# A change to a kernel

A Trainium2 kernel in raw Bass. Each change is traced through the code before it is run; then its result is given, and at the end why.

## The inputs

From the reference program:

~~~python
kernel_name = 'mk_sandwich_d4_jaxref_r8_647c21'
~~~

The reference program's inputs, by name, type and shape:

~~~text
L0_attn_x: float32 [8, 256, 128]
L0_attn_W_qk: float32 [128, 128]
L0_attn_W_v: float32 [128, 128]
L0_attn_alibi_slope: float32 [1]
L0_ffn_Wr: float32 [8, 128]
L0_ffn_br: float32 [8]
L0_ffn_W1: float32 [8, 512, 128]
L0_ffn_b1: float32 [8, 512]
L0_ffn_W2: float32 [8, 128, 512]
L0_ffn_b2: float32 [8, 128]
L0_ffn_ln_w: float32 [128]
L0_ffn_ln_b: float32 [128]
L1_attn_W_qkv: float32 [384, 128]
L1_attn_W_proj: float32 [128, 128]
L1_attn_b_proj: float32 [128]
L1_attn_ln_gamma: float32 [128]
L1_attn_ln_beta: float32 [128]
L1_attn_spatial_centers: float32 [128, 2]
L1_ffn_router_w: float32 [8, 128]
L1_ffn_router_bias: float32 [8]
L1_ffn_sw1: float32 [128, 256]
L1_ffn_sw3: float32 [128, 256]
L1_ffn_sw2: float32 [256, 128]
L1_ffn_ew1: float32 [8, 128, 128]
L1_ffn_ew2: float32 [8, 128, 128]
L2_attn_Wq: float32 [128, 128]
L2_attn_bq: float32 [128]
L2_attn_Wk: float32 [128, 128]
L2_attn_bk: float32 [128]
L2_attn_Wv: float32 [128, 128]
L2_attn_bv: float32 [128]
L2_attn_Wo: float32 [128, 128]
L2_attn_bo: float32 [128]
L2_ffn_shared_up: float32 [1, 128, 512]
L2_ffn_shared_down: float32 [1, 512, 128]
L2_ffn_routed_up: float32 [8, 128, 512]
L2_ffn_routed_down: float32 [8, 512, 128]
L2_ffn_router_w: float32 [128, 8]
L3_attn_W_in: float32 [128, 512]
L3_attn_conv_w: float32 [256, 4]
L3_attn_conv_b: float32 [256]
L3_attn_W_x: float32 [256, 129]
L3_attn_A_log: float32 [256, 64]
L3_attn_dt_bias: float32 [256]
L3_attn_D: float32 [256]
L3_attn_W_out: float32 [256, 128]
L3_ffn_Wr: float32 [128, 8]
L3_ffn_br: float32 [8]
L3_ffn_W1: float32 [8, 128, 512]
L3_ffn_b1: float32 [8, 512]
L3_ffn_W2: float32 [8, 512, 128]
L3_ffn_b2: float32 [8, 128]
~~~

## The kernel

This version passes the check below. Parts that the changes do not touch are left out, as marked.

~~~python
from contextlib import ExitStack
import numpy as np
import concourse.bass as bass
from concourse import mybir
ALU = mybir.AluOpType
ACT = mybir.ActivationFunctionType
F32 = mybir.dt.float32
BF16 = mybir.dt.bfloat16
AX_X = mybir.AxisListType.X
P = 128
D = 128
SEQ = 256
NSEQ = 8
GT = 512
GROUPS = NSEQ * SEQ // GT
TILES = GT // P
PAIR = GT // SEQ
HEADS = 16
HD = D // HEADS
QUAD = 32
HG = HEADS // 4
PARTS = 3
BLOCK = PARTS * HD
PRODUCTS = PARTS * BLOCK
E = 8
# ... lines 26 to 40 left out
EARLY = 15
ARENA = 193600
# ... lines 43 to 49 stand in the diff
    "pos_b": 176640, "a1_bias3": 178176, "a1_last3": 178960, "a1_one3": 179232, "ones_row": 179488,
    "a3_wc": 180288, "a3_wz": 184384, "a3_wx": 185408, "a3_skip": 186464, "a3_dtb": 187488,
# ... lines 52 to 59 left out
class Steps:
    def __init__(self, engine, sem, g, per):
        self.engine, self.sem, self.g, self.per, self.n = engine, sem, g, per, 0
    def __call__(self, instruction):
        instruction.then_inc(self.sem, 1)
        self.n += 1
        self.engine.wait_ge(self.sem, self.g * self.per + self.n)
    def close(self, missing=0):
        assert self.n + missing == self.per, f"{self.n} linked steps, {self.per} stated"
# ... lines 69 to 71 left out
SPLIT = 2 * (PARTS - 1)
TOP2 = 11
STEPS = {
    "a0": HEAD + PAIR + 1 + TILES + TAIL,
    "f0": HEAD + 1 + TOP2 + 5 + 1 + NORM + 2 + TAIL,
    "a1": 1 + HEAD + SPLIT + NORM + 2 + PAIR * SPLIT + TILES + 1 + TAIL,
    "f1": HEAD + 3 + TOP2 + 11 + TAIL,
    "a2": HEAD + SPLIT + PAIR * SPLIT + TILES + TAIL,
    "f2": HEAD + 1 + 3 + TOP2 + 2 + TAIL,
    "a3": HEAD,
    "f3": HEAD + 1 + TOP2 + 5 + 1 + TAIL,
}
def build(nc, t, out):
    ctx = ExitStack()
    with ctx:
        def sb(name, shape, dt=F32):
            return ctx.enter_context(nc.sbuf_tensor(name, shape, dt))
        def sem(name):
            return ctx.enter_context(nc.semaphore(name))
        bank = ctx.enter_context(nc.psum_tensor("bank", [P, 8, 512], F32))
        arena = sb("arena", [P, ARENA // 4])
        def at(name, shape, dt=F32, skip=0):
            size = 2 if dt == BF16 else 4
            n = size
            for d in shape[1:]:
                n *= d
            lo = PLACE[name] + skip
            assert lo % 4 == 0 and lo + n <= ARENA, name
            a = arena[0:shape[0], lo // 4:(lo + n + 3) // 4]
            if dt == BF16:
                a = a.bitcast(BF16)[:, 0:n // 2]
            names = "abcdef"[:len(shape) - 1]
            if len(shape) > 2:
                a = a.rearrange(f"p ({' '.join(names)}) -> p {' '.join(names)}", **dict(zip(names, shape[1:])))
            return a
        stream = sb("stream", [P, GROUPS * TILES, D])
# ... lines 108 to 113 stand in the diff
        var_eps = sb("var_eps", [P, TILES])
        rstd = sb("rstd", [P, TILES])
        minus_half = sb("minus_half", [P, TILES])
        ident = sb("ident", [P, P])
# ... lines 118 to 121 left out
        hidden_room = at("hidden_room", [P, 8 * GT])
        rooms_ab = [at(f"rooms_{n}", [P, 8 * GT]) for n in range(2)]
        rooms = [at(f"room{n}", [P, 4 * GT]) for n in range(2)]
        rooms += [r[:, n * 4 * GT:(n + 1) * 4 * GT] for r in rooms_ab for n in range(2)]
        room_s = at("room_s", [P, 2 * GT])
        w = {}
        for name, shape, dt in [
# ... lines 129 to 143 left out
            ("f2_up", [P, (1 + E) * 512], F32), ("f2_down", [P, (1 + E) * 512], F32),
# ... lines 145 to 148 left out
        w["a0_rel"], w["a0_mask"] = rooms[2][:, 0:3 * P], rooms[2][:, 3 * P:6 * P]
        w["a2_pos"] = rooms[3][0:HEADS, 0:SEQ]
        w["a1_across"], w["a1_inside"], a1_dist = (rooms[5][:, 2 * BW * n:2 * BW * (n + 1)].rearrange("p (a c) -> p a c", a=2)
                                                   for n in range(3))
        a1_dy = rooms[5][:, 6 * BW:7 * BW]
        loaded = {k: sem(f"loaded_{k}") for k in ("x", "const", "a0", "f0", "a1", "f1", "a2", "f2", "a3", "f3")}
        setup = sem("setup")
        pool_setup = sem("pool_setup")
        act_setup = sem("act_setup")
        head_var = sem("head_var")
        head_rstd = sem("head_rstd")
        var_ready = sem("var_ready")
        rstd_ready = sem("rstd_ready")
        normed_ready = sem("normed_ready")
        xt_ready = sem("xt_ready")
        normed_t_ready = sem("normed_t_ready")
        stored = sem("stored")
        blocks = ("a0", "f0", "a1", "f1", "a2", "f2", "a3", "f3")
        steps = {k: sem(f"steps_{k}") for k in blocks}
# ... lines 168 to 173 stand in the diff
            return norms_before[k] + g * norms_per[k] + i + 1
        def past_outputs(engine, k, g):
            engine.wait_ge(var_ready, norm_no(k, g, 0) - 1)
        def unit_no(k, g):
            return GROUPS * blocks.index(k) + g
        def following(g):
            return (g + 1) % GROUPS
        def moments(dve, rows, eps, link, done):
# ... lines 182 to 188 left out
            dve.tensor_scalar(mean[:, :, 0], total, 0.5, None, ALU.mult)
            dve.tensor_scalar(inner, inner, 1.0 / D, eps, ALU.mult, ALU.add)
            link(dve.scalar_tensor_tensor(outer, apart, 0.25, apart, ALU.mult, ALU.mult))
            dve.tensor_tensor(var_eps[:, :], inner, outer, ALU.add).then_inc(done, 1)
        def stream_tile(g, i):
# ... lines 194 to 218 stand in the diff
            for n in range(TILES):
                m = dve.tensor_scalar(y[:, n, :], source[:, n, :], mean[:, n, :], rstd[:, n:n + 1],
                                      ALU.subtract, ALU.mult)
            link(m)
        def norm_pool(pool, k, g, i):
            pool.wait_ge(var_ready, norm_no(k, g, i))
            pool.tensor_tensor(rstd[:, :], var_eps[:, :], minus_half[:, :], ALU.pow).then_inc(rstd_ready, 1)
# ... lines 226 to 229 left out
        a0 = {k: sem(f"a0_{k}") for k in ("q_psum", "q", "v_psum", "v", "s_psum", "s", "p", "pt_psum", "pt", "o_psum")}
        a0_room = hidden_room[:, 0:2 * GT + 9 * PAIR * P]
        a0_q = a0_room[:, 0:GT]
        a0_v = a0_room[:, GT:2 * GT].rearrange("p (t d) -> p t d", d=D)
        a0_s, a0_p, a0_pt = (a0_room[:, 2 * GT + n * 3 * PAIR * P:2 * GT + (n + 1) * 3 * PAIR * P]
                             .rearrange("p (b c) -> p b c", b=PAIR) for n in range(3))
        a0_bias = at("a0_bias", [P, 3 * P])
# ... lines 237 to 239 left out
        def a0_tensor(pe, g):
            pe.wait_ge(normed_t_ready, unit_no("a0", g) + 1)
            pe.matmul(bank[:, 0, :], w["a0_w"][:, 0:D], normed_t[:, :], start=True, stop=True).then_inc(a0["q_psum"], 1)
            for i in range(TILES):
                m = pe.matmul(bank[:, 1, i * D:(i + 1) * D], normed_t[:, i * P:(i + 1) * P], w["a0_w"][:, D:2 * D],
# ... lines 245 to 247 left out
            for b in range(PAIR):
                at = b * SEQ
                pe.matmul(bank[:, 2 + b, 0:P], a0_q[:, at:at + P], normed_t[:, at:at + P], start=True, stop=True)
                pe.matmul(bank[:, 2 + b, P:3 * P], a0_q[:, at + P:at + 2 * P], normed_t[:, at:at + 2 * P],
                          start=True, stop=True).then_inc(a0["s_psum"], 1)
            for b in range(PAIR):
                pe.wait_ge(a0["p"], (g * PAIR + b) * 2 + 2)
                for n in range(3):
                    m = pe.transpose(bank[:, 4 + b, n * P:(n + 1) * P], a0_p[:, b, n * P:(n + 1) * P], ident[:, :])
# ... lines 257 to 266 left out
        def a0_scalar(act, g):
            act.wait_ge(a0["q_psum"], g + 1)
            act.activation(a0_q[:, :], bank[:, 0, :], ACT.Copy, scale=float(D) ** -0.5).then_inc(a0["q"], 1)
# ... lines 270 to 275 left out
            for b in range(PAIR):
                act.wait_ge(a0["pt_psum"], g * PAIR + b + 1)
                act.activation(a0_pt[:, b, :], bank[:, 4 + b, 0:3 * P], ACT.Copy).then_inc(a0["pt"], 1)
            head_scalar(act, unit_no("a0", g) + 1, 7)
        def a0_vector(dve, g):
# ... lines 281 to 297 left out
            link.close()
        mh_room = room_s[:, :].rearrange("p (c t) -> p c t", c=2)
        mh_parts = at("mh_parts", [P, 2, PARTS, GT], BF16)
# ... lines 301 to 304 left out
        mh_v = rooms[0][:, :].rearrange("p (t h r) -> p t h r", t=TILES, h=HEADS)
# ... lines 306 to 308 left out
        pos_done = sem("pos_done")
        k_rows = sem("k_rows")
        max_f = at("max_f", [PARTS * HEADS, GT])
        max_b = at("max_b", [PARTS * HEADS, GT], BF16)
        mh_p = hidden_room[:, :].rearrange("p (j c) -> p j c", j=8)
        mh_ot = rooms[1][:, :].rearrange("p (n q) -> p n q", q=SEQ)
        ones_row = at("ones_row", [1, P])
        mh_rec = at("mh_rec", [P, TILES, HEADS])
        mh_on = hidden_room[:, 0:GT].rearrange("p (t h d) -> p t h d", t=TILES, h=HEADS)
        mh_ont = hidden_room[:, GT:2 * GT]
        q_scr = nc.dram_tensor("q_scr", [PARTS, HD, HEADS, GT], BF16).ap()
        k_scr = nc.dram_tensor("k_scr", [2 * PARTS - 1, HD, HEADS, GT], BF16).ap()
# ... lines 321 to 326 left out
        dy_sem = sem("dy_sem")
        MH_SEMS = ("q_psum", "q", "q_parts", "k_psum", "k", "k_round", "k_left", "v_psum", "v", "written", "stacked0", "stacked1",
                   "s_psum", "max", "max3", "maxt_psum", "max_parts", "max_rows", "st_psum",
                   "p", "ot_psum", "ot", "otb_psum", "on", "ont_psum", "ont", "proj", "proj_read")
        mh = {s: sem(f"mh_{s}") for s in MH_SEMS}
# ... lines 332 to 340 stand in the diff
            for c, (name, scale) in enumerate((("q", float(HD) ** -0.5), ("k", 1.0))):
                act.wait_ge(s[f"{name}_psum"], m0 + 1)
                if masked:
                    m = act.activation(mh_room[:, c, :], bank[:, banks[c], :], ACT.Identity, bias=w["a2_qkb"][:, c:c + 1],
                                       scale=scale)
                else:
                    m = act.activation(mh_room[:, c, :], bank[:, banks[c], :], ACT.Copy, scale=scale)
                m.then_inc(s[name], 1)
        def round_keys(act, k, g, part):
            m0 = mh_unit(k, g)
            if part == 0:
                act.wait_ge(mh["k"], m0 + 1)
            else:
                act.wait_ge(mh["k_left"], m0 * (PARTS - 1) + part)
            act.activation(mh_parts[:, 1, part, :], mh_room[:, 1, :], ACT.Copy).then_inc(mh["k_round"], 1)
        def split_queries(dve, k, g, link):
            dve.wait_ge(mh["q"], mh_unit(k, g) + 1)
            left = mh_room[:, 0, :]
            for part in range(PARTS - 1):
                link(dve.tensor_copy(mh_parts[:, 0, part, :], left))
                link(dve.tensor_tensor(left, left, mh_parts[:, 0, part, :], ALU.subtract))
            dve.tensor_copy(mh_parts[:, 0, PARTS - 1, :], left).then_inc(mh["q_parts"], 1)
        def row_chunk(pe, k, m, b, c):
            qt, h0, to = c // 8, 2 * (c % 8), bank[:, 6 + c % 2, :].rearrange("p (c k) -> p c k", c=2)
            rows, keys = slice(0, ROWS), P * (qt + 1) if k == "a2" else SEQ
            if c == 0:
                pe.wait_ge(mh[f"stacked{b}"], (m + 1) * 16 * 2 * PARTS)
            if c >= 2:
                pe.wait_ge(mh["max"], (m * PAIR + b) * CHUNKS + c - 1)
            for j in range(2):
                i = pe.matmul(to[:, j, 0:keys], q_stack[rows, h0 + j, b, qt * P:(qt + 1) * P], k_stack[rows, h0 + j, b, 0:keys],
                              start=not (k == "a2" and j), stop=True, skip_group_check=k == "a2" and j == 1)
            if k == "a2":
                i = pe.matmul(to[:, :, qt * P:(qt + 1) * P], ident_b[:, :], causal[:, None, :].to_broadcast([P, 2, P]),
                              start=False, stop=True, skip_group_check=True)
            i.then_inc(mh["s_psum"], 1)
        def turned_maxima(pe, m, b):
            pe.wait_ge(mh["max3"], m * PAIR + b + 1)
            for i in range(2):
                t_ = pe.transpose(bank[0:PARTS * QUAD, 6, i * P:(i + 1) * P],
# ... lines 381 to 395 stand in the diff
                            mh_max[:, tiles_, 0:1, 0:HEADS].to_broadcast([P, 2, PARTS - 1, HEADS])).then_inc(mh["max3"], 1)
            dve.wait_ge(mh["maxt_psum"], m * PAIR + b + 1)
            left = bank[0:PARTS * HEADS, 6, 0:SEQ]
            of_b = slice(b * SEQ, (b + 1) * SEQ)
            for part in range(PARTS - 1):
                link(dve.tensor_copy(max_b[:, of_b], left))
                link(dve.scalar_tensor_tensor(max_f[:, of_b], max_b[:, of_b], w["part_masks"][0:PARTS * HEADS, part:part + 1],
                                              left, ALU.mult, ALU.add))
                left = max_f[:, of_b]
            dve.tensor_copy(max_b[:, of_b], left).then_inc(mh["max_parts"], 1)
        def mh_tensor(pe, k, g, last):
            s, masked, m0, wt = mh, k == "a2", mh_unit(k, g), w[f"{k}_w"]
# ... lines 408 to 441 left out
            def weighted_values(n):
# ... lines 443 to 446 left out
                if n == 2:
                    if last:
                        pe.wait_ge(normed_t_ready, unit_no(k, g) + 2)
# ... lines 450 to 453 left out
                to = bank[:, 4 + n // 2 % 2, (n % 2) * SEQ:(n % 2 + 1) * SEQ]
# ... lines 455 to 503 left out
        def mh_scalar(act, k, g, last):
            s, masked, m0 = mh, k == "a2", mh_unit(k, g)
            for n in range(PAIR * HG):
# ... lines 507 to 516 left out
                if n == 0:
                    act.wait_ge(s["v_psum"], m0 + 1)
                    act.activation(mh_v[:, :, :, 0:HD], bank[:, 6, :].rearrange("p (t h d) -> p t h d", t=TILES, h=HEADS),
                                   ACT.Copy).then_inc(s["v"], 1)
# ... lines 521 to 530 left out
            act.activation(mh_ont[:, :], bank[:, 4, :], ACT.Copy).then_inc(s["ont"], 1)
# ... lines 532 to 535 left out
        def mh_vector(dve, k, g, last):
# ... lines 537 to 556 left out
            if k == "a1":
# ... lines 558 to 567 left out
            link.close(0 if not last else 2 * SPLIT)
        def mh_pool(pool, k, g):
            s, left, m0 = mh, mh_room[:, 1, :], mh_unit(k, g)
            for part in range(PARTS - 1):
                pool.wait_ge(s["k_round"], m0 * PARTS + part + 1)
                pool.tensor_tensor(left, left, mh_parts[:, 1, part, :], ALU.subtract).then_inc(s["k_left"], 1)
        def max_rows(act, m, b):
            act.wait_ge(mh["max_parts"], m * PAIR + b + 1)
            act.dma_start(q_stack[MAX_ROWS, :, b, :], max_b[:, b * SEQ:(b + 1) * SEQ]).then_inc(mh["max_rows"], 16)
        def stacks(sp, k, g, first):
            s, m0 = mh, mh_unit(k, g)
            def to_scr(scr, first, last, c):
                sp.dma_start(scr[first:last].rearrange("a i h t -> (i h) a t"),
                             mh_parts[:, c, 0:last - first, :]).then_inc(s["written"], 16)
# ... lines 582 to 587 left out
            for b in range(PAIR):
                if not first:
                    sp.wait_ge(s["st_psum"], (m0 - 1) * PAIR * HEADS + (b + 1) * HEADS)
                for r in range(PARTS):
                    for stack, scr in ((q_stack, q_scr[:]), (k_stack, k_scr[r:r + PARTS])):
                        sp.dma_start(stack[BLOCK * r:BLOCK * (r + 1), :, b, :],
                                     scr[:, :, :, b * SEQ:(b + 1) * SEQ].rearrange("a i h t -> (a i) h t"))\
# ... lines 595 to 602 stand in the diff
        AHEAD = {"f0": 3, "f1": 5, "f2": 3, "f3": 3}
        def hidden(k, i, f, tokens=slice(None)):
# ... lines 605 to 610 stand in the diff
        work2 = sb("work2", [P, TILES, E])
        hot1 = sb("hot1", [P, TILES, E])
        hot2 = sb("hot2", [P, TILES, E])
        gates = sb("gates", [P, TILES, E])
        gates_t = at("gates_t", [E, GT])
        top = sb("top", [P, 8, TILES])
        silu1 = room_s[:, :].rearrange("p (f t) -> p f t", f=2)
        MOE_SEMS = ("logit_psum", "exp_in", "exp_out", "gates", "gt_psum", "gt", "b2_psum", "up_psum", "hidden", "down_psum", "added", "silu", "shared")
        ONLY = {"gates": ("f0", "f3"), "gt_psum": ("f0", "f3"), "gt": ("f0", "f3"), "b2_psum": ("f0", "f3"),
                "silu": ("f1",), "shared": ("f1",)}
        moe = {k: {s: sem(f"{k}_{s}") for s in MOE_SEMS if k in ONLY.get(s, (k,))} for k in ("f0", "f1", "f2", "f3")}
        EXPERTS = {"f0": [(4, e) for e in range(E)], "f1": [(2, None)] + [(1, e) for e in range(E)],
                   "f2": [(4, None)] + [(4, e) for e in range(E)], "f3": [(4, e) for e in range(E)]}
        def up_tiles(k, i):
            return sum((2 if k == "f1" and gate is None else 1) * n for n, gate in EXPERTS[k][:i])
        def hid_tiles(k, i):
            return sum(n for n, _ in EXPERTS[k][:i])
        def moe_tensor(pe, k, g, last):
# ... lines 629 to 634 stand in the diff
                              start=True, stop=True)
            m.then_inc(s["logit_psum"], 1)
            def up_to(i):
                n_tiles, gate = ex[i]
                n_up = 2 * n_tiles if k == "f1" and gate is None else n_tiles
                for f in range(n_up):
                    u = up_tiles(k, i) + f
                    if u >= 4:
                        if k == "f1" and u < 6:
                            pe.wait_ge(s["silu"], g * 2 + u - 4 + 1)
                        elif k == "f1" and u < 8:
# ... lines 646 to 648 left out
                    pe.matmul(bank[:, u % 4, :], up[:, u * P:(u + 1) * P], normed_t[:, :], start=True, stop=True)\
                      .then_inc(s["up_psum"], 1)
            def down_from(i):
                n_tiles, _ = ex[i]
                h0 = hid_tiles(k, i)
                if k == "f1" and i == 0:
                    pe.wait_ge(s["shared"], (g + 1) * 2)
                else:
                    pe.wait_ge(s["hidden"], g * own + up_tiles(k, i) + n_tiles - n_shared)
                if i < 2:
                    past_outputs(pe, k, g)
                else:
                    pe.wait_ge(s["added"], g * len(ex) + i - 1)
                for t_ in range(TILES):
# ... lines 663 to 676 stand in the diff
                    pe.wait_ge(s["gt"], g + 1)
                    for t_ in range(TILES):
# ... lines 679 to 693 stand in the diff
                    m = act.activation(work[:, :, :], logits[:, :, :], ACT.Exp, scale=-1.0)
                elif k == "f2":
                    m = act.activation(work[:, :, :], work[:, :, :], ACT.Exp)
                else:
                    m = act.activation(top[:, 5, :], top[:, 4, :], ACT.Exp)
                m.then_inc(s["exp_out"], 1)
# ... lines 700 to 705 stand in the diff
                        act.activation(silu1[:, f, :], bank[:, f, :], ACT.Silu).then_inc(s["silu"], 1)
                    continue
                if i >= RING[k]:
                    act.wait_ge(s["down_psum"], g * len(ex) + i - RING[k] + 1)
                for f in range(n_tiles):
                    u = up_tiles(k, i) + f
                    act.wait_ge(s["up_psum"], g * ups + u + 1)
                    func = ACT.Relu if k == "f3" else ACT.Gelu
                    if k in ("f0", "f3"):
                        m = act.activation(hidden(k, i, f), bank[:, u % 4, :], func, bias=w[f"{k}_b1"][:, u:u + 1])
# ... lines 716 to 733 stand in the diff
                return a[:, :, None].to_broadcast([P, TILES, E])
            def top_one(scores, best, hot):
# ... lines 736 to 743 left out
                top_one(sel[:, :, :], top[:, 1, :], hot2[:, :, :])
            if k in ("f0", "f3"):
# ... lines 746 to 751 stand in the diff
                link(dve.tensor_tensor(top[:, 3, :], top[:, 5, :], top[:, 2, :], ALU.mult))
                link(dve.tensor_tensor(hot1[:, :, :], hot1[:, :, :], spread(top[:, 2, :]), ALU.mult))
                link(dve.tensor_tensor(hot2[:, :, :], hot2[:, :, :], spread(top[:, 3, :]), ALU.mult))
                dve.tensor_tensor(gates[:, :, :], hot1[:, :, :], hot2[:, :, :], ALU.add).then_inc(s["gates"], 1)
            elif k == "f1":
                dve.tensor_copy(logits[:, :, :], logit_psum).then_inc(s["exp_in"], 1)
                for f in range(2):
# ... lines 759 to 764 stand in the diff
                link(dve.tensor_tensor(logits[:, :, :], gates[:, :, :], w["f1_br"][:, :, :], ALU.add))
                top_two(logits[:, :, :])
# ... lines 767 to 777 left out
            else:
                link(dve.tensor_reduce(top[:, 2, :], logit_psum, AX_X, ALU.max))
                dve.tensor_tensor(work[:, :, :], logit_psum, spread(top[:, 2, :]), ALU.subtract).then_inc(s["exp_in"], 1)
# ... lines 781 to 784 left out
                top_two(logits[:, :, :])
                link(dve.tensor_tensor(hot1[:, :, :], hot1[:, :, :], hot2[:, :, :], ALU.add))
# ... lines 787 to 805 stand in the diff
                    if k == "f3" and i == 0:
                        m = dve.tensor_scalar(y[:, t_, :], part, gates[:, t_, gate:gate + 1], None, ALU.mult)
                    elif k == "f0" and i == 0:
                        m = dve.scalar_tensor_tensor(y[:, t_, :], part, gates[:, t_, gate:gate + 1], normed[:, t_, :],
                                                     ALU.mult, ALU.add)
                    elif gate is not None:
                        m = dve.scalar_tensor_tensor(y[:, t_, :], part, gates[:, t_, gate:gate + 1], y[:, t_, :],
                                                     ALU.mult, ALU.add)
                    elif k == "f1":
                        m = dve.tensor_copy(y[:, t_, :], part)
                    else:
# ... lines 817 to 822 stand in the diff
                link(dve.tensor_tensor(y[:, :, :], y[:, :, :], w["f0_ln"][:, None, D:2 * D].to_broadcast([P, TILES, D]), ALU.add))
            tail_vector(dve, k, g, link)
            link.close()
# ... lines 826 to 829 left out
        ss = {s: sem(f"a3_{s}") for s in SS_SEMS}
# ... lines 831 to 859 left out
        xc_t = at("xc_t", [P, 2, HALVES, GT])
# ... lines 861 to 893 left out
        def padded_head(act, g):
            act.wait_ge(xt_ready, unit_no("a3", g) + 1)
            if g >= 2:
                act.wait_ge(ss["in_psum"], in_psum(g - 2, "z1"))
            act.activation(xpad[:, g % 2, :, TAPS - 1:], bank[:, 7, :].rearrange("p (b t) -> p b t", b=PAIR), ACT.Copy)\
               .then_inc(normed_t_ready, 1)
        def scan_tensor(pe):
            def conv(g):
                q = g % 2
                pe.wait_ge(normed_t_ready, unit_no("a3", g) + 1)
# ... lines 904 to 1026 left out
            head_tensor(pe, unit_no("f3", 0), 7)
        def scan_scalar(act):
# ... lines 1029 to 1042 left out
            for g in range(GROUPS):
# ... lines 1044 to 1047 left out
                act.activation(c_raw[:, g, :], bank[:, 7, 0:SEQ], ACT.Copy).then_inc(ss["c_raw"], 1)
# ... lines 1049 to 1065 left out
            def decays(f):
# ... lines 1067 to 1076 left out
                to = decay[c % 2].rearrange("p a t d u -> p (a t) (d u)")[:, :, 16 * k8:16 * (k8 + 1)].rearrange("p x (d u) -> p x d u", u=2)
                act.activation(to, bank[:, fill_bank(f), :].rearrange("p (d x u) -> p x d u", d=8, u=2), ACT.Exp).then_inc(ss["decay"], 1)
# ... lines 1079 to 1095 left out
        def scan_pool(pool):
# ... lines 1097 to 1101 left out
            for g in range(GROUPS):
# ... lines 1103 to 1109 left out
                for part in range(PARTS):
                    to = u_parts[:, q, part * TILES:(part + 1) * TILES, :]
                    if part:
                        pool.wait_ge(ss["u_steps"], u_step(g, f"left{part - 1}"))
                    pool.tensor_copy(to, left).then_inc(ss["u_steps"], 1)
                    if part < PARTS - 1:
                        pool.wait_ge(ss["u_steps"], u_step(g, f"round{part}"))
                        pool.tensor_tensor(left, left, to, ALU.subtract).then_inc(ss["u_steps"], 1)
# ... lines 1118 to 1151 left out
        def scan_vector(dve):
# ... lines 1153 to 1206 left out
            for g in range(GROUPS):
                if g + 1 < GROUPS:
                    dve.wait_ge(xt_ready, unit_no("a3", g) + 1)
# ... lines 1210 to 1218 left out
            def advance(s_):
# ... lines 1220 to 1224 left out
                for n in range(2):
                    of = slice(2 * n, 2 * n + 2)
# ... lines 1227 to 1231 left out
                for n in range(2):
                    of = slice(2 * n, 2 * n + 2)
# ... lines 1234 to 1278 left out
            dve.wait_ge(xt_ready, unit_no("f3", 0))
# ... lines 1280 to 1282 left out
        def scan_queue(sp, load):
# ... lines 1284 to 1289 left out
            sp.wait_ge(moe["f0"]["added"], GROUPS * E)
# ... lines 1291 to 1302 left out
            sp.wait_ge(steps["f2"], GROUPS * STEPS["f2"])
# ... lines 1304 to 1332 left out
            def bring_drive(sc):
                if sc >= 2:
                    sp.wait_ge(ss["b"], SUB * (sc - 1))
                to = ss[f"u_in{sc % 2}"]
                for pg in range(2):
                    lo = 64 * pg
                    sp.dma_start(u_mov[lo:lo + ROWS_K, sc % 2, :, :].rearrange("r t d -> r (t d)"),
                                 up_scr[pg, :, :, sc * SUB:(sc + 1) * SUB, :, :].rearrange("i b t a d -> (i b) (t a d)")[:, None, :]
                                 .to_broadcast([6, PARTS, 2 * SUB * DI]))\
                      .then_inc(to, 16)
                    sp.dma_start(b_stat[lo:lo + ROWS_K, sc % 2, :, :].rearrange("r t n -> r (t n)"),
                                 bp_scr[pg, :, :, sc * SUB:(sc + 1) * SUB, :, :].rearrange("b j t a n -> (b j) (t a n)")[None, :, :]
                                 .to_broadcast([PARTS, 6, 2 * SUB * P]))\
                      .then_inc(to, 16)
            def bring_rows(c):
                if c:
                    sp.wait_ge(ss["gated"], c)
                for to, scr in ((xd_in, xd_scr), (zs_in, zs_scr)):
                    sp.dma_start(to, scr.rearrange("(s c t) d -> c s t d", s=NSEQ, c=NCH)[c]).then_inc(ss["rows_in"], 16)
# ... lines 1352 to 1354 left out
            sp.wait_ge(normed_ready, TILES * unit_no("f3", 0))
# ... lines 1356 to 1361 left out
            for n in range(SEQ // SUB):
# ... lines 1363 to 1370 left out
                if c == NCH - 1 and dg == 0:
                    sp.wait_ge(ss["h"], 2 * CH * (NCH - 1))
                    load("f3")
        with_x = t["x"].rearrange("(g t p) d -> g p t d", t=TILES, p=P)
        out_rows = out.rearrange("(s c t) d -> c s t d", s=NSEQ, c=NCH)
        LOADS = {
            "const": ["ident", "rank8", "causal2", "part_masks"],
            "a0": ["a0_w", "a0_rel", "a0_mask", "a0_slope"],
            "a1": ["a1_w", "a1_rows", "a1_across", "a1_down", "a1_inside", "a1_part"],
            "a2": ["a2_w", "a2_qkb", "a2_rows", "a2_pos"],
            "a3": ["a3_wc", "a3_winx", "a3_wz", "a3_wx", "a3_wout", "a3_skip", "a3_dtb", "a3_convb", "a3_alog"],
            "f0": ["f0_wr", "f0_br", "f0_b1", "f0_b2", "f0_ln", "f0_up", "f0_down"],
            "f1": ["f1_wr", "f1_br", "f1_up", "f1_down"],
            "f2": ["f2_wr", "f2_up", "f2_down"],
            "f3": ["f3_wr", "f3_br", "f3_b1", "f3_b2", "f3_up", "f3_down"],
        }
        causal2_f = rooms[4][:, 0:2 * P].rearrange("p (a c) -> p a c", a=2)
        tiles = dict(w, ident=ident, rank8=rank8, causal2=causal2_f)
# ... lines 1389 to 1394 left out
        def _(sp):
            for g in range(GROUPS):
                sp.dma_start(stream[:, g * TILES:(g + 1) * TILES, :], with_x[g]).then_inc(loaded["x"], 16)
            def load(k):
                for name in LOADS[k]:
# ... lines 1400 to 1406 stand in the diff
                if k == "a2":
                    sp.wait_ge(setup, SETUP_ALL)
                    sp.dma_start(pos_scr.rearrange("a h t -> h a t"), pos_b[:, :, :]).then_inc(pos_done, 16)
                    sp.wait_ge(pos_done, 16)
# ... lines 1411 to 1416 stand in the diff
            scan_queue(sp, load)
            sp.wait_ge(steps["f3"], GROUPS * STEPS["f3"])
# ... lines 1419 to 1421 left out
        PEELED = ("f0", "a1", "f1", "a2", "f2")
        def unit_pool(pool, k, g, last):
            head_pool(pool, unit_no(k, g) + 1)
            if k in ("a1", "a2") and not last:
                mh_pool(pool, k, g + 1)
            if last and k in THEN:
                mh_pool(pool, THEN[k], 0)
# ... lines 1429 to 1432 left out
        def _(pool):
# ... lines 1434 to 1438 left out
            for k in blocks:
                if k == "f0":
# ... lines 1441 to 1451 left out
        def unit_scalar(act, k, g, last):
            if k == "a0":
                a0_scalar(act, g)
            elif k in ("a1", "a2"):
# ... lines 1456 to 1459 left out
        def _(act):
# ... lines 1461 to 1466 left out
            head_scalar(act, 0, 7)
            for k in blocks:
                if k == "f3":
                    need(act, "f3")
                if k in ("a1", "a2"):
                    max_rows(act, mh_unit(k, 0), 0)
# ... lines 1473 to 1479 left out
        def banks_free(pe, before):
            if before in moe:
                pe.wait_ge(moe[before]["added"], GROUPS * len(EXPERTS[before]))
            elif before in ("a1", "a2"):
                pe.wait_ge(mh["proj_read"], mh_unit(before, GROUPS - 1) + 1)
            elif before == "a3":
# ... lines 1486 to 1488 left out
        def unit_tensor(pe, k, g, last):
            if k == "a0":
                a0_tensor(pe, g)
            elif k in ("a1", "a2"):
                mh_tensor(pe, k, g, last)
            else:
                moe_tensor(pe, k, g, last)
        @block.tensor
        def _(pe):
            pe.wait_ge(setup, SETUP_ALL)
            for k in blocks:
                need(pe, k)
                if k == "a2":
                    pe.wait_ge(pos_done, 16 * (1 + PAIR))
                if k == "a0":
                    head_tensor(pe, 0, 7)
# ... lines 1505 to 1513 stand in the diff
                with pe.Fori(0, GROUPS - (k in PEELED)) as g:
# ... lines 1515 to 1517 left out
        def unit_vector(dve, k, g, last):
            if k == "a0":
                a0_vector(dve, g)
            elif k in ("a1", "a2"):
                mh_vector(dve, k, g, last)
            else:
                moe_vector(dve, k, g, last)
        @block.vector
        def _(dve):
            link = Steps(dve, setup, 0, SETUP_ALL)
            link(dve.memset(rooms[0][:, :], 0.0))
# ... lines 1529 to 1534 left out
            need(dve, "const", "a0", "a1", "a2", "a3")
            link(dve.tensor_copy(ident_b[:, :], ident[:, :]))
            link(dve.tensor_copy(causal[:, :], causal2_f[:, 0, :]))
            link(dve.tensor_copy(causal_t[:, :], causal2_f[:, 1, :]))
            link(dve.scalar_tensor_tensor(a0_bias[:, :], w["a0_rel"][:, :], w["a0_slope"][:, 0:1], w["a0_mask"][:, :],
# ... lines 1540 to 1589 left out
            link.close()
            need(dve, "x")
            for k in blocks:
                if k in moe:
                    need(dve, k)
# ... lines 1595 to 1604 stand in the diff
                    continue
                with dve.Fori(0, GROUPS - (k in PEELED)) as g:
# ... lines 1607 to 1611 left out
def arrange(a):
# ... lines 1613 to 1624 left out
    t["ident"] = np.eye(P, dtype=f)
# ... lines 1626 to 1636 left out
    at = np.clip(np.arange(BW) - 1, 0, P - 1)
# ... lines 1638 to 1690 left out
~~~

## The check

Each version is built for the chip and then run in the instruction-level simulator with its race detector on. The run must end, and the outputs must be finite and agree with the reference within bounds. A version can fail by a data race, a semaphore race, a deadlock, NaN or inf, wrong values, a read of memory that it has not written, or a refusal by the build. The simulator fills memory that was never written with NaN and refuses most reads of bytes that still belong to an earlier tile.

## Change 1, to the kernel above

~~~diff
--- before.py
+++ after.py
@@ -43,7 +43,7 @@
 PLACE = {
     "f2_up": 0, "f2_down": 18432, "hidden_room": 36864, "rooms_1": 53248, "rooms_0": 69632,
     "room0": 86016, "room1": 94208, "room_s": 102400, "mh_parts": 106496, "mh_max": 112640,
-    "max_f": 114176, "max_b": 116224, "a0_bias": 117248,
+    "max_f": 114176, "max_b": 191360, "normed_2": 114176, "normed_t2": 116224, "a0_bias": 117248,
     "f0_up": 118784, "f0_down": 135168, "f1_up": 151552, "f1_down": 157696,
     "a0_w": 162816, "a1_w": 163840, "a2_w": 165888, "a1_rows": 167936, "a2_rows": 169984, "f0_ln": 171008,
     "a3_alog": 172032, "a3_winx": 172544, "ap_parts": 173568,
@@ -108,6 +108,8 @@
         normed = sb("normed", [P, TILES, D])
         normed_t = sb("normed_t", [P, GT])
         y = sb("y", [P, TILES, D])
+        normed_2 = at("normed_2", [P, TILES, D])
+        normed_t2 = at("normed_t2", [P, GT])
         stats = sb("stats", [P, TILES, 6])
         mean = sb("mean", [P, TILES, 1])
         spread_ = sb("spread_", [P, 4, TILES])
@@ -168,6 +170,7 @@
         first_steps = sem("first_steps")
         first_max = sem("first_max")
         first_qk = sem("first_qk")
+        carried = sem("carried")
         norms_per = {k: 1 for k in blocks} | {"f0": 2, "a1": 2, "a3": 0}
         norms_before = {k: GROUPS * sum(norms_per[b] for b in blocks[:i]) for i, k in enumerate(blocks)}
         def norm_no(k, g, i):
@@ -194,25 +197,25 @@
             return stream[:, bass.ds(g * TILES + i, 1), :].rearrange("p a d -> p (a d)")
         def head_moments(dve, g, link):
             moments(dve, lambda i: stream_tile(g, i), LN_EPS, link, head_var)
-        def head_normalize(dve, u, g):
+        def head_normalize(dve, u, g, to=normed):
             dve.wait_ge(head_rstd, u + 1)
             for i in range(TILES):
-                dve.tensor_scalar(normed[:, i, :], stream_tile(g, i), mean[:, i, :], rstd[:, i:i + 1],
+                dve.tensor_scalar(to[:, i, :], stream_tile(g, i), mean[:, i, :], rstd[:, i:i + 1],
                                   ALU.subtract, ALU.mult).then_inc(normed_ready, 1)
-        def head_vector(dve, u, g, link):
+        def head_vector(dve, u, g, link, to=normed):
             head_moments(dve, g, link)
-            head_normalize(dve, u, g)
+            head_normalize(dve, u, g, to)
         def head_pool(pool, u):
             pool.wait_ge(head_var, u + 1)
             pool.tensor_tensor(rstd[:, :], var_eps[:, :], minus_half[:, :], ALU.pow).then_inc(head_rstd, 1)
-        def head_tensor(pe, u, b):
+        def head_tensor(pe, u, b, of=normed):
             for i in range(TILES):
                 pe.wait_ge(normed_ready, u * TILES + i + 1)
-                m = pe.transpose(bank[:, b, i * P:(i + 1) * P], normed[:, i, :], ident[:, :])
+                m = pe.transpose(bank[:, b, i * P:(i + 1) * P], of[:, i, :], ident[:, :])
             m.then_inc(xt_ready, 1)
-        def head_scalar(act, u, b):
+        def head_scalar(act, u, b, to=normed_t):
             act.wait_ge(xt_ready, u + 1)
-            act.activation(normed_t[:, :], bank[:, b, :], ACT.Copy).then_inc(normed_t_ready, 1)
+            act.activation(to[:, :], bank[:, b, :], ACT.Copy).then_inc(normed_t_ready, 1)
         def norm_of(dve, k, g, i, source, eps, link):
             moments(dve, lambda n: source[:, n, :], eps, link, var_ready)
             dve.wait_ge(rstd_ready, norm_no(k, g, i))
@@ -332,9 +335,9 @@
         CHUNKS = 16
         def mh_unit(k, g):
             return g if k == "a1" else g + GROUPS
-        def qk_tensor(pe, k, g, c, b):
+        def qk_tensor(pe, k, g, c, b, of=normed_t):
             pe.wait_ge(normed_t_ready, unit_no(k, g) + 1)
-            pe.matmul(bank[:, b, :], w[f"{k}_w"][:, c * D:(c + 1) * D], normed_t[:, :], start=True, stop=True)\
+            pe.matmul(bank[:, b, :], w[f"{k}_w"][:, c * D:(c + 1) * D], of[:, :], start=True, stop=True)\
               .then_inc(mh["k_psum" if c else "q_psum"], 1)
         def qk_scalar(act, k, g, banks):
             s, masked, m0 = mh, k == "a2", mh_unit(k, g)
@@ -381,15 +384,20 @@
                                   mh_maxes[:, 2 * b + i, :], ident[:, :])
             t_.then_inc(mh["maxt_psum"], 1)
         def row_maxima(dve, k, m, b, link, between=None):
-            for c in range(CHUNKS):
-                if c == CHUNKS // 2 and between is not None:
-                    between()
+            chunk_maxima(dve, k, m, b, range(CHUNKS // 2))
+            if between is not None:
+                between()
+            chunk_maxima(dve, k, m, b, range(CHUNKS // 2, CHUNKS))
+            maxima_parts(dve, m, b, link)
+        def chunk_maxima(dve, k, m, b, chunks):
+            for c in chunks:
                 qt, h0 = c // 8, 2 * (c % 8)
                 dve.wait_ge(mh["s_psum"], (m * PAIR + b) * CHUNKS + c + 1)
                 keys = P * (qt + 1) if k == "a2" else SEQ
                 scores = bank[:, 6 + c % 2, :].rearrange("p (c k) -> p c k", c=2)[:, :, 0:keys]
                 dve.tensor_reduce(mh_max[:, 2 * b + qt, 0, h0:h0 + 2], scores, AX_X, ALU.max, negate=True)\
                    .then_inc(mh["max"], 1)
+        def maxima_parts(dve, m, b, link):
             dve.wait_ge(mh["max"], (m * PAIR + b + 1) * CHUNKS)
             tiles_ = slice(2 * b, 2 * b + 2)
             dve.tensor_copy(mh_max[:, tiles_, 1:PARTS, 0:HEADS],
@@ -595,8 +603,7 @@
                           .then_inc(s[f"stacked{b}"], 16)
         def places(*of):
             return [r[:, n * GT:(n + 1) * GT] for r in of for n in range(r.shape[1] // GT)]
-        PLACES = {"f0": places(rooms[1], room_s, mh_parts[:, :, :, :].rearrange("p c a t -> p (c a t)").bitcast(F32)[:, 0:2 * GT],
-                               hidden_room),
+        PLACES = {"f0": places(rooms[1], w["f2_up"][:, 0:4 * GT], hidden_room),
                   "f1": places(hidden_room, rooms[1]),
                   "f2": places(hidden_room, rooms_ab[1]), "f3": places(hidden_room, rooms_ab[1])}
         RING = {"f0": 4, "f1": 1 + E, "f2": 4, "f3": 4}
@@ -605,6 +612,7 @@
             place = i % RING[k] * 4 + f if k != "f1" else f if i == 0 else 1 + i
             return PLACES[k][place][:, tokens]
         THEN = {"f0": "a1", "f1": "a2"}
+        CHUNKS_BESIDE = (4, 5)
         logits = sb("logits", [P, TILES, E])
         sel = sb("sel", [P, TILES, E])
         work = sb("work", [P, TILES, E])
@@ -629,6 +637,8 @@
             s, ex, up, down = moe[k], EXPERTS[k], w[f"{k}_up"], w[f"{k}_down"]
             n_shared = 4 if k == "f1" else 0
             own = up_tiles(k, len(ex)) - n_shared
+            ahead = last and k in THEN
+            first_m = mh_unit(THEN[k], 0) if ahead else None
             pe.wait_ge(normed_t_ready, unit_no(k, g) + 1)
             for i in range(TILES):
                 m = pe.matmul(bank[:, 6, i * E:(i + 1) * E], normed_t[:, i * P:(i + 1) * P], w[f"{k}_wr"][:, :],
@@ -663,14 +673,28 @@
                     for f in range(n_tiles):
                         m = pe.matmul(bank[:, 4 + i % 2, t_ * D:(t_ + 1) * D], hidden(k, i, f, slice(t_ * P, (t_ + 1) * P)),
                                       down[:, (h0 + f) * D:(h0 + f + 1) * D], start=f == 0, stop=f == n_tiles - 1)
-                m.then_inc(s["down_psum"], 1)
+                    if t_ == TILES - 1:
+                        m.then_inc(s["down_psum"], 1)
+                    if ahead and k == "f0" and i in CHUNKS_BESIDE:
+                        for c in range(2):
+                            row_chunk(pe, THEN[k], first_m, 0, 8 * CHUNKS_BESIDE.index(i) + 2 * t_ + c)
             for i in range(AHEAD[k]):
                 up_to(i)
+            if ahead:
+                head_tensor(pe, unit_no(k, g) + 1, 7, normed_2)
             for i in range(len(ex)):
                 if i + AHEAD[k] < len(ex):
                     up_to(i + AHEAD[k])
-                if i == 3 and k in ("f0", "f3"):
+                if ahead and i == 0:
+                    pe.wait_ge(s["exp_in"], g + 1)
+                    for c in range(2):
+                        qk_tensor(pe, THEN[k], 0, c, 7 - c, normed_t2)
+                if ahead and k == "f0" and i == CHUNKS_BESIDE[-1] + 1:
+                    turned_maxima(pe, first_m, 0)
+                if i == (1 if ahead else 3) and k in ("f0", "f3"):
                     pe.wait_ge(s["gates"], g + 1)
+                    if ahead:
+                        pe.wait_ge(mh["k"], first_m + 1)
                     for t_ in range(TILES):
                         m = pe.transpose(bank[0:E, 7, t_ * P:(t_ + 1) * P], gates[:, t_, :], ident[:, :])
                     m.then_inc(s["gt_psum"], 1)
@@ -679,15 +703,20 @@
                         m = pe.matmul(bank[:, 6, t_ * D:(t_ + 1) * D], gates_t[:, t_ * P:(t_ + 1) * P], w[f"{k}_b2"][:, :],
                                       start=True, stop=True)
                     m.then_inc(s["b2_psum"], 1)
-                if i == len(ex) - AHEAD[k]:
+                if i == len(ex) - AHEAD[k] and not ahead:
                     head_tensor(pe, unit_no(k, g) + 1, 7)
-                if i == len(ex) - AHEAD[k] + 1 and last and k in THEN:
-                    for c in range(2):
-                        qk_tensor(pe, THEN[k], 0, c, 7 - c)
                 down_from(i)
+            if ahead and k == "f1":
+                pe.wait_ge(pos_done, 16 * (1 + PAIR))
+                for c in range(CHUNKS):
+                    row_chunk(pe, THEN[k], first_m, 0, c)
+                turned_maxima(pe, first_m, 0)
         def moe_scalar(act, k, g, last):
             s, ex = moe[k], EXPERTS[k]
             ups = up_tiles(k, len(ex))
+            ahead = last and k in THEN
+            qk_at = up_tiles(k, AHEAD[k]) + EXPERTS[k][AHEAD[k]][0] - 1
+            rounds_at = (qk_at, qk_at + 2, qk_at + 4) if k == "f0" else (qk_at, qk_at + 1, qk_at + 2)
             def gate_exponential():
                 act.wait_ge(s["exp_in"], g + 1)
                 if k == "f1":
@@ -700,6 +729,8 @@
             for i, (n_tiles, gate) in enumerate(ex):
                 if i == AHEAD[k]:
                     gate_exponential()
+                    if ahead:
+                        head_scalar(act, unit_no(k, g) + 1, 7, normed_t2)
                 if k == "f1" and gate is None:
                     for f in range(n_tiles):
                         act.wait_ge(s["up_psum"], g * ups + f + 1)
@@ -716,18 +747,25 @@
                     else:
                         m = act.activation(hidden(k, i, f), bank[:, u % 4, :], func)
                     m.then_inc(s["hidden"], 1)
+                    if ahead and u == qk_at:
+                        qk_scalar(act, THEN[k], 0, (7, 6))
+                    if ahead and u in rounds_at:
+                        round_keys(act, THEN[k], 0, rounds_at.index(u))
             if last and k == "f2":
                 padded_head(act, 0)
+            elif ahead:
+                act.activation(normed_t[:, :], normed_t2[:, :], ACT.Copy).then_inc(carried, 1)
             else:
                 head_scalar(act, unit_no(k, g) + 1, 7)
-            if last and k in THEN:
-                qk_scalar(act, THEN[k], 0, (7, 6))
-                for part in range(PARTS):
-                    round_keys(act, THEN[k], 0, part)
         def moe_vector(dve, k, g, last):
             s, ex = moe[k], EXPERTS[k]
             ups = up_tiles(k, len(ex))
             link = Steps(dve, steps[k], g, STEPS[k])
+            ahead = last and k in THEN
+            if ahead:
+                first_m = mh_unit(THEN[k], 0)
+                first = Steps(dve, first_qk, 0 if k == "f0" else 1, SPLIT + 1)
+                first_rows = Steps(dve, first_max, 0 if k == "f0" else 1, SPLIT)
             dve.wait_ge(s["logit_psum"], g + 1)
             logit_psum = bank[:, 6, 0:TILES * E].rearrange("p (t e) -> p t e", e=E)
             def spread(a):
@@ -746,6 +784,8 @@
                 link(dve.tensor_tensor(logits[:, :, :], logit_psum, w[f"{k}_br"][:, :, :], ALU.add))
                 top_two(logits[:, :, :])
                 dve.tensor_tensor(top[:, 4, :], top[:, 1, :], top[:, 0, :], ALU.subtract).then_inc(s["exp_in"], 1)
+                if ahead:
+                    head_vector(dve, unit_no(k, g) + 1, following(g), link, normed_2)
                 dve.wait_ge(s["exp_out"], g + 1)
                 link(dve.tensor_scalar(top[:, 6, :], top[:, 5, :], 1.0, None, ALU.add))
                 link(dve.reciprocal(top[:, 2, :], top[:, 6, :]))
@@ -759,6 +799,8 @@
                     dve.wait_ge(s["silu"], g * 2 + f + 1)
                     dve.wait_ge(s["up_psum"], g * ups + 2 + f + 1)
                     dve.tensor_tensor(hidden(k, 0, f), bank[:, 2 + f, :], silu1[:, f, :], ALU.mult).then_inc(s["shared"], 1)
+                if ahead:
+                    head_vector(dve, unit_no(k, g) + 1, following(g), link, normed_2)
                 dve.wait_ge(s["exp_out"], g + 1)
                 link(dve.tensor_scalar(work[:, :, :], work[:, :, :], 1.0, None, ALU.add))
                 link(dve.reciprocal(gates[:, :, :], work[:, :, :]))
@@ -787,19 +829,24 @@
                 link(dve.tensor_tensor(gates[:, :, :], logits[:, :, :], hot1[:, :, :], ALU.mult))
             if k in ("f0", "f3"):
                 dve.wait_ge(s["gates"], g + 1)
+            if ahead:
+                split_queries(dve, THEN[k], 0, first)
             for i, (_, gate) in enumerate(ex):
-                if i == 3 and k in ("f0", "f3"):
+                if i == (1 if ahead else 3) and k in ("f0", "f3"):
                     dve.wait_ge(s["gt_psum"], g + 1)
                     dve.tensor_copy(gates_t[:, :], bank[0:E, 7, :]).then_inc(s["gt"], 1)
-                if i == 4 and k in ("f0", "f3"):
+                if i == (2 if ahead else 4) and k in ("f0", "f3"):
                     dve.wait_ge(s["b2_psum"], g + 1)
                     link(dve.tensor_tensor(y[:, :, :], bank[:, 6, :].rearrange("p (t d) -> p t d", d=D), y[:, :, :], ALU.add))
-                if i == len(ex) - AHEAD[k] - 1:
+                if i == len(ex) - AHEAD[k] - 1 and not ahead:
                     head_vector(dve, unit_no(k, g) + 1, following(g), link)
-                if i == len(ex) - 1 and last and k in THEN:
-                    first = Steps(dve, first_qk, 0 if k == "f0" else 1, SPLIT)
-                    split_queries(dve, THEN[k], 0, first)
-                    first.close()
+                if ahead and k == "f0":
+                    if i == 1:
+                        first(dve.tensor_copy(normed[:, :, :], normed_2[:, :, :]))
+                    if i in CHUNKS_BESIDE:
+                        chunk_maxima(dve, THEN[k], first_m, 0, range(8 * CHUNKS_BESIDE.index(i), 8 * CHUNKS_BESIDE.index(i) + 8))
+                    if i == CHUNKS_BESIDE[-1] + 1:
+                        maxima_parts(dve, first_m, 0, first_rows)
                 dve.wait_ge(s["down_psum"], g * len(ex) + i + 1)
                 for t_ in range(TILES):
                     part = bank[:, 4 + i % 2, t_ * D:(t_ + 1) * D]
@@ -817,6 +864,11 @@
                         m = dve.tensor_tensor(y[:, t_, :], part, normed[:, t_, :], ALU.add)
                 m.then_inc(s["added"], 1)
                 dve.wait_ge(s["added"], g * len(ex) + i + 1)
+            if ahead:
+                if k == "f1":
+                    row_maxima(dve, THEN[k], first_m, 0, first_rows)
+                first.close(0 if k == "f0" else 1)
+                first_rows.close()
             if k == "f0":
                 norm_of(dve, k, g, 0, y, 1e-12, link)
                 link(dve.tensor_tensor(y[:, :, :], y[:, :, :], w["f0_ln"][:, None, 0:D].to_broadcast([P, TILES, D]), ALU.mult))
@@ -1400,7 +1452,7 @@
                     to = tiles[name]
                     sp.dma_start(to[tuple([slice(None)] * len(to.shape))], t[name]).then_inc(loaded[k], 16)
             for k in LOADS:
-                if k != "f3":
+                if k not in ("f2", "f3"):
                     load(k)
             sp.wait_ge(k_rows, 3)
             for k in ("a1", "a2"):
@@ -1411,6 +1463,7 @@
                     sp.wait_ge(mh["st_psum"], GROUPS * PAIR * HEADS)
                     for b in range(PAIR):
                         sp.dma_start(k_stack[POS_ROWS, :, b, :], pos_scr).then_inc(pos_done, 16)
+                    load("f2")
                 stacks(sp, k, 0, True)
                 with sp.Fori(1, GROUPS) as g:
                     stacks(sp, k, g, False)
@@ -1505,9 +1558,7 @@
                 else:
                     banks_free(pe, blocks[blocks.index(k) - 1])
                 if k in ("a1", "a2"):
-                    for c in range(CHUNKS):
-                        row_chunk(pe, k, mh_unit(k, 0), 0, c)
-                    turned_maxima(pe, mh_unit(k, 0), 0)
+                    pe.wait_ge(carried, 1 if k == "a1" else 2)
                 if k == "a3":
                     scan_tensor(pe)
                     continue
@@ -1595,10 +1646,6 @@
                 if k == "a0":
                     first = Steps(dve, first_steps, 0, HEAD)
                     head_vector(dve, 0, 0, first)
-                    first.close()
-                if k in ("a1", "a2"):
-                    first = Steps(dve, first_max, 0 if k == "a1" else 1, SPLIT)
-                    row_maxima(dve, k, mh_unit(k, 0), 0, first)
                     first.close()
                 if k == "a3":
                     scan_vector(dve)
~~~

### Trace

1. The diff, in order.
- PLACE: `max_b` moves to 191360; `normed_2` lies at 114176 and `normed_t2` at 116224.
- Two new tiles and the semaphore `carried`.
- The head and qk helpers take a source or a target.
- `row_maxima` is split in two.
- `PLACES["f0"]` puts slots 4 to 7 in `f2_up`.
- Tensor side: head, qk, gate transpose, score chunks and turned maxima run inside the last f0 and f1 units.
- Scalar side: head copy into `normed_t2`, qk copies and roundings earlier, then a `carried` copy.
- Vector side: head, split, a copy to `normed`, chunk maxima.
- Queue: the f2 load is delayed to the a2 branch.
- Block a1/a2 prologues are removed on tensor and vector; tensor waits on `carried`.

2. Space. `normed_2` is 4*128*4 = 2048 B, 114176 to 116224, exactly over `max_f`. `normed_t2` covers 116224 to 118272, over the old `max_b` and the start of `a0_bias` (117248 to 118784). `a0_bias` is read only in a0, before any f0 unit. `max_b` needs 512*2 = 1024 B, ending at 192384, below 193600. Its new neighbours are in left-out entries, so no overlap can be shown.

3. Places. `rooms[1]` gives 4, `f2_up[:, 0:4*GT]` gives 4, `hidden_room` 8: 16 = RING 4 * 4. Does the f2 load overwrite hidden data? It is now issued after `sp.wait_ge(mh["st_psum"], GROUPS * PAIR * HEADS)`, which needs the score products of every a1 unit and so all f0 down matmuls. `room_s` and `mh_parts` are no longer f0 places, so early q/k writes there do not collide.

4. f0 last unit, start. Tensor runs up tiles 0..11, then `head_tensor(..., 7, normed_2)`, waiting on `normed_ready`. Vector increments `exp_in`, then runs head moments (pool answers `head_rstd` first in `unit_pool`) and normalizes. Nothing there needs the scalar engine. Scalar finishes i=0..2, does the exponential and then `head_scalar` on `xt_ready`. No cycle.

5. i=0: tensor does up 12..15, waits for `exp_in`, then qk to banks 7 and 6. Bank 7 was read by the head copy, covered by `normed_t_ready`; bank 6 held logits, and the linked read precedes `exp_in`. `qk_at` = 12+4-1 = 15, so scalar copies q and k after u=15, which tensor has issued. Vector's `split_queries` waits on `mh["q"]`, met here. Rounds fall at 15, 17, 19; pool's `k_left` answers `k_round`. At u=16 scalar waits for `down_psum` of expert 0; its down matmuls need only hidden 0..3.

6. Gates at i=1: tensor waits for `gates` and `mh["k"]`, then transposes into bank 7. Could q's read of bank 7 still run? The k copy follows q's on the scalar queue, which the Trainium skill's page "TensorE: Matmul & The Clock Gate" calls strict FIFO, and the k wait follows both. Vector copies `gates_t` at i=1, needing only `down_psum` 1. The b2 product goes to bank 6, whose k read is covered by the same wait. Vector adds it at i=2.

7. Chunks. At i=4 `down_from` waits for `added` >= 3, meaning vector has finished i=2 and with it the bank 6 read. Bank 7's gate read was covered by `gt`. After t_=0 come chunks 0,1; chunk 2 waits for `max` >= 1, supplied by vector at i=4, reachable once `down_psum` 4 is there. `down_psum` 5 is given at t_=3 before chunks 6,7. At i=5 chunks 8..15 run likewise; vector's first need is `down_psum` 5 and then `s_psum`. At i=6 tensor waits for `max3`; vector reaches `maxima_parts` after `down_psum` 6, gives `max3`, and tensor answers `maxt_psum`. `stacked0` needs the third rounding at u=19, which follows u=19's hidden, all without tensor's help.

8. Does `max_f` overwrite `normed_2` too soon? It is written at i=6; tensor's read ended at `xt_ready`, vector's own copy to `normed` at i=1 is linked. That copy reads tiles written under `normed_ready`, which vector does not wait on itself. The q wait before it passes through tensor's `normed_ready` waits, so it is ordered. It follows i=0's read of `normed` as residual, closed by the `added` wait.

9. Step counts. f0: split 4 + copy 1 = SPLIT+1 = 5. f1: g=1 starts at 5, takes 4, `close(1)`. `first_max`: 2 parts * 2 links = 4 = SPLIT, with base 0 then 4. Tail and head links still sum to the same STEPS, because one head call replaces another.

10. `normed_t`: scalar overwrites it after every `up_psum` wait, so tensor's readers are done, the logit matmuls being earlier still. Tensor's a1 and a2 units wait for `carried` 1 and 2. `normed_t2` is rewritten in f1 only after a1 has passed.

11. f1 last unit. `silu1` is `room_s`, and qk copies write `room_s`: is vector finished with it? `qk_at` = 8+1-1 = 8. The tensor branch for u=6,7 has its exact wait left out, but q/k also pass through `head_tensor`, which waits for `normed_ready`, and vector's head follows both `shared` products. Ordered. Rounds at 8, 9, 10 lie inside 0..11. Tensor's up 8 needs hidden of u=4, given; then `exp_in` and `normed_t_ready` are available.

12. f1 after the loop: tensor waits for `pos_done` 48, where the queue needs only a1's `st_psum`, then runs 16 chunks; vector runs `row_maxima` in step. Banks 6 and 7 are free, since `stacked0` follows the q/k copies. `hidden_room` and `rooms[1]` are not touched by scores.

13. f1 does not copy `normed_2` to `normed`. Would a2 need it? STEPS gives a1 NORM+2 and an extra 1 that a2 lacks, and `norms_per` agrees, so the residual of a normalized input fits a1 only; the a2 vector lines are left out.

14. Removed prologues: `need(pe, "a1")` is no longer ahead of the chunks, but stack rows reach tensor through the queue's `k_rows` wait and then `stacked0`; weights `a1_w` were already used early and `setup` covers the a1/a2 loads.

15. Weighing: every new wait traced has an earlier supplier, and the shared bytes are handed over in order. The riskiest access is row chunks in banks 6 and 7 beside the experts, closed by `added` >= 3 and `gt`. The residue is the unseen neighbour of `max_b` and a2's unseen use of `normed`. The forecast is a pass.

Verdict before the run: it passes the check (chance of passing: 82 in 100).

### Result

The version passed the check.

## Why change 1 passed

A near version failed with a data race:

~~~text
RaceCondition: Single-core race (core 0)
READ(arena) without proper synchronization with prior op WRITE(arena) which is Pool instruction #32, but this READ is only synchronized with Pool instructions through #30.
Prior Instruction I-1040 :  PL TensorTensor wait:S[mh_k_round]>=2 out=[dt.float32@arena_set+26112:[[48400, 128], [1, 512]]] in=[dt.float32@arena_set+26112:[[48400, 128], [1, 512]], dt.bfloat16@arena_set+55296:[[96800, 128], [1, 512]]] op=AluOpType.subtract  update:S[mh_k_left]++1
[cut]
~~~

From that version to this one:

~~~diff
--- before.py
+++ after.py
@@ -604,6 +604,5 @@
         def places(*of):
             return [r[:, n * GT:(n + 1) * GT] for r in of for n in range(r.shape[1] // GT)]
-        PLACES = {"f0": places(rooms[1], room_s, mh_parts[:, :, :, :].rearrange("p c a t -> p (c a t)").bitcast(F32)[:, 0:2 * GT],
-                               hidden_room),
+        PLACES = {"f0": places(rooms[1], w["f2_up"][:, 0:4 * GT], hidden_room),
                   "f1": places(hidden_room, rooms[1]),
                   "f2": places(hidden_room, rooms_ab[1]), "f3": places(hidden_room, rooms_ab[1])}
@@ -1454,5 +1453,5 @@
                     sp.dma_start(to[tuple([slice(None)] * len(to.shape))], t[name]).then_inc(loaded[k], 16)
             for k in LOADS:
-                if k != "f3":
+                if k not in ("f2", "f3"):
                     load(k)
             sp.wait_ge(k_rows, 3)
@@ -1465,4 +1464,5 @@
                     for b in range(PAIR):
                         sp.dma_start(k_stack[POS_ROWS, :, b, :], pos_scr).then_inc(pos_done, 16)
+                    load("f2")
                 stacks(sp, k, 0, True)
                 with sp.Fori(1, GROUPS) as g:
~~~

Moving the a1 query and key work earlier in the last f0 unit puts writes to `room_s` and `mh_parts` among the expert products. The place most likely to break is `PLACES["f0"]`. Its second four slots were `room_s` and part of `mh_parts`, and experts 1 and 5 use slots 4 to 7. The line `places(rooms[1], w["f2_up"][:, 0:4 * GT], hidden_room)` takes them away.

The near version kept the old slots. Its message names Pool I-1040, the second key subtraction. Float offset 26112 is byte 104448, which is `room_s` plus 2048: `mh_room[:, 1, :]`, and also f0 slot 5. The bf16 input is at byte 110592, key part 1 in `mh_parts`. The reader is cut from the message; likely it is a down matmul of expert 1 reading slot 5, since no wait orders that product against `k_left`. Its hidden values would also have been overwritten.

Borrowing `f2_up` is sound because `load("f2")` now follows `sp.wait_ge(mh["st_psum"], GROUPS * PAIR * HEADS)`, that is 128. That count comes from a1, whose last units follow every f0 down product. The rule comes from the code and the message: two uses of the same bytes by different engines, at least one of them a write, need an ordering wait.

The trace in hindsight. Step 3 decided it: it saw both the slot move and the delayed load.

False words:
- Step 5, "its down matmuls need only hidden 0..3": for i < 2 `down_from` also calls `past_outputs`, a wait on `var_ready`. Its count comes from norms of earlier units, so no cycle follows.
- Step 6, "needing only `down_psum` 1": vector also waits for `gt_psum`, which tensor gives before it waits for `gt`, so no cycle follows.
- Step 7, "all without tensor's help": scalar's u=19 waits for `up_psum` at g*32+20 and expert 4 waits for `down_psum`. Tensor gives both before the chunks, so no cycle follows.
- Step 12, "the queue needs only a1's `st_psum`": it also waits for `setup` and for `pos_done` 16.
- Step 13, "an extra 1": a1 has two beyond NORM+2, so it exceeds a2 by NORM+4.

Steps 2, 11 and 13 leaned on left-out lines: the neighbours of `max_b`, the f1 up waits, and a2's use of `normed`. The simulator's pass settles these for the simulator; it does not settle the chip.

To carry over. When work of the next block is moved earlier beside a running one, compare its buffers with every slot the running block's ring uses; if the ring moves onto a weight's bytes, check that the weight's load waits for the ring's last reader.
